# A change to a kernel

A Trainium2 kernel in raw Bass. Each change is traced through the code before it is run; then its result is given, and at the end why.

## The inputs

From the reference program:

~~~python
kernel_name = 'mk_hybrid_d2_jaxref_r8_6a40ac'
~~~

The reference program's inputs, by name, type and shape:

~~~text
L0_attn_a_x: float32 [1, 2048, 128]
L0_attn_a_W_r: float32 [128, 128]
L0_attn_a_W_k: float32 [128, 128]
L0_attn_a_W_v: float32 [128, 128]
L0_attn_a_W_w: float32 [128, 128]
L0_attn_a_W_o: float32 [128, 128]
L0_attn_a_u: float32 [16, 8]
L0_attn_a_tm_r: float32 [128]
L0_attn_a_tm_k: float32 [128]
L0_attn_a_tm_v: float32 [128]
L0_attn_a_tm_w: float32 [128]
L0_attn_a_ln_w: float32 [8]
L0_attn_a_ln_b: float32 [8]
L0_attn_b_W_qkv: float32 [384, 128]
L0_attn_b_W_out: float32 [128, 128]
L0_ffn_Wg: float32 [128, 8]
L0_ffn_bg: float32 [8]
L0_ffn_W1: float32 [8, 128, 256]
L0_ffn_b1: float32 [8, 256]
L0_ffn_W2: float32 [8, 256, 128]
L0_ffn_b2: float32 [8, 128]
L1_attn_a_W_q: float32 [128, 128]
L1_attn_a_W_k: float32 [128, 128]
L1_attn_a_W_v: float32 [128, 128]
L1_attn_a_b_q: float32 [128]
L1_attn_a_b_k: float32 [128]
L1_attn_a_b_v: float32 [128]
L1_attn_b_wq: float32 [128, 1024]
L1_attn_b_wk_down: float32 [128, 64]
L1_attn_b_wv_down: float32 [128, 64]
L1_attn_b_wk_up: float32 [32, 128]
L1_attn_b_wv_up: float32 [32, 128]
L1_attn_b_wo: float32 [1024, 128]
L1_ffn_W1: float32 [128, 512]
L1_ffn_b1: float32 [512]
L1_ffn_W2: float32 [512, 128]
L1_ffn_b2: float32 [128]
L1_ffn_ln_gamma: float32 [128]
L1_ffn_ln_beta: float32 [128]
L1_ffn_Wr: float32 [128, 8]
L1_ffn_br: float32 [8]
~~~

## The kernel

This version passes the check below. Parts that the changes do not touch are left out, as marked.

~~~python
from contextlib import ExitStack
import numpy as np
import concourse.bass as bass
from concourse import mybir
F32 = mybir.dt.float32
BF16 = mybir.dt.bfloat16
I32 = mybir.dt.int32
ALU = mybir.AluOpType
ACT = mybir.ActivationFunctionType
AX = mybir.AxisListType
RADD = bass.bass_isa.ReduceOp.add
P = 128
T = 2048
NT = T // P
CH = 512
NC = T // CH
TPC = CH // P
MASKED = -1.0e30
LOWEST = -3.0e38
class Stage:
    next_ln = None
    tiles_ahead = 0
    def sync(self, sp):
        pass
    def gpsimd(self, g):
        pass
    def tensor(self, pe):
        pass
    def scalar(self, s):
        pass
    def vector(self, v):
        pass
# ... lines 33 to 36 left out
class Chain:
    def __init__(self, eng, sem, base=0):
        self.eng, self.sem, self.base, self.n = eng, sem, base, 0
    def mark(self, ins):
        self.n += 1
        return ins.then_inc(self.sem, 1)
    def wait(self):
        self.eng.wait_ge(self.sem, self.base + self.n)
    def __call__(self, ins):
        self.mark(ins)
        self.wait()
class Kernel:
    def __init__(self, nc, ctx, dram):
        self.nc, self.ctx, self.d = nc, ctx, dram
        self.n_sem = 0
        sb = self.sb
        self.X = sb("X", [P, NT, P])
        self.H = sb("H", [P, NT, P])
        self.HT = sb("HT", [P, 1 + T])
        self.cst = sb("cst", [P, CST_COLS])
        self.gates = sb("gates", [P, NT, 8])
        self.experts_mem = ExpertsMemory(self)
        self.causal_mem = CausalMemory(self)
        self.router_mem = RouterMemory(self)
        self.ident = self.cst[:, 0:P]
# ... lines 62 to 67 stand in the diff
        self.identb = sb("identb", [P, P], BF16)
        self.onesb = sb("onesb", [P, P], BF16)
        self.zerosb = sb("zerosb", [P, 2], BF16)
        self.eps = sb("eps", [P, 1])
        self.PS = ctx.enter_context(nc.psum_tensor("PS", [P, 8, CH], F32))
    def sb(self, name, shape, dt=F32, ctx=None):
        return (ctx or self.ctx).enter_context(self.nc.sbuf_tensor("sb_" + name, shape, dt))
    def sem(self, name):
        self.n_sem += 1
# ... lines 77 to 83 stand in the diff
        self.mv = k.sb("mv", [P, NT, 2])
        self.sd = k.sb("sd", [P, NT])
        self.rstd = k.sb("rstd", [P, NT])
        self.uses = 0
        self.moments = k.sem("ln_moments")
        self.deviation = k.sem("ln_deviation")
        self.normed = k.sem("ln_normed")
        self.turned = k.sem("ln_turned")
        self.ready = k.sem("ln_ready")
        self.steps = k.sem("ln_steps")
class ExpertsMemory:
    def __init__(self, k):
        self.hid = [k.sem(f"hid{b}") for b in range(4)]
        self.hid_used = [k.sem(f"hid_used{b}") for b in range(4)]
        self.out = [k.sem(f"expert{b}") for b in range(2)]
        self.out_used = [k.sem(f"expert_used{b}") for b in range(2)]
        self.ready = k.sem("experts_ready")
        self.hid_count = self.out_count = self.ready_count = 0
class CausalMemory:
    def __init__(self, k):
        self.first = [k.sem(f"first{h}") for h in range(2)]
        self.filled = k.sem("filled")
        self.constants = k.sem("constants")
        self.vproj = k.sem("vproj")
        self.values = k.sem("values")
        self.rests = k.sem("rests")
        self.rounded = k.sem("rounded")
        self.uses = self.first_count = self.constant_count = self.rest_count = self.rounded_count = 0
class RouterMemory:
    def __init__(self, k):
        self.logits = k.sem("logits")
        self.read = k.sem("logits_read")
        self.shifted = k.sem("logits_shifted")
        self.exps = k.sem("router_exps")
        self.steps = k.sem("router_steps")
        self.uses = self.step_count = 0
        self.p = k.sb("rt_p", [P, NT, 8])
        self.a = k.sb("rt_a", [P, NT, 1])
        self.left = k.sb("rt_left", [P, NT, 8])
        self.sel = k.sb("rt_sel", [P, 2, NT, 8])
class LayerNorm(Stage):
    def __init__(self, k, src, dst, dst_t, src_ready, gamma=None, beta=None, banks=(0, 1, 2, 3)):
        self.k, self.src, self.dst, self.dst_t = k, src, dst, dst_t
        self.src_ready, self.gamma, self.beta, self.banks = src_ready, gamma, beta, banks
        self.mem = k.ln_mem
        self.use = self.mem.uses
        self.mem.uses += 1
        self.ready = self.mem.ready
        self.ahead = 0
    def statistics(self, v, n, tiles):
        for i in range(tiles):
            v.bn_stats(self.mem.stats[:, bass.ds(n + i, 1), :], self.src[:, bass.ds(n + i, 1), :]) \
                .then_inc(self.mem.steps, 1)
    def chunk_ready(self, c):
        return self.use * NC + c + 1
    @property
    def all_ready(self):
        return self.use * NC + NC
    def vector(self, v):
        m, first = self.mem, self.use * (NT + 1)
# ... lines 144 to 159 left out
    def tensor(self, pe):
        for c in range(NC):
            if self.banks[c] in self.banks[:c]:
                pe.wait_ge(self.ready, self.chunk_ready(c - 2))
            pe.wait_ge(self.mem.normed, self.chunk_ready(c))
            for i in range(TPC):
                ins = pe.transpose(self.k.PS[:, self.banks[c], i * P:(i + 1) * P], self.dst[:, c * TPC + i, :],
                                   self.k.ident)
            ins.then_inc(self.mem.turned, 1)
    def scalar(self, s):
# ... lines 170 to 172 left out
        for c in range(NC):
            s.wait_ge(m.turned, self.chunk_ready(c))
            out = self.dst_t[:, 1 + c * CH:1 + (c + 1) * CH]
            if self.gamma is None:
                s.activation(out, self.k.bank(self.banks[c]), ACT.Copy).then_inc(m.ready, 1)
            else:
                s.activation(out, self.k.bank(self.banks[c]), ACT.Identity, bias=self.beta,
                             scale=self.gamma).then_inc(m.ready, 1)
class Setup(Stage):
    STEPS = 13
    def __init__(self, k):
        self.k = k
        sb = k.sb
# ... lines 186 to 190 left out
        self.steps = k.sem("setup_steps")
        self.ready = k.sem("setup_ready")
        self.zeroed = k.sem("setup_zeroed")
# ... lines 194 to 210 left out
        k.woutT = sb("woutT", [P, 4, P])
        k.bv = sb("bv", [P, P])
# ... lines 213 to 218 stand in the diff
        sb = lambda n, sh, dt=F32: self.k.sb(n, sh, dt, ctx)
        self.k.wT = sb("wT", [P, 5, P])
        self.k.wvrep = sb("wvrep", [P, 8, P])
        self.rows = sb("rows", [32, P])
# ... lines 223 to 276 left out
    def sync(self, sp):
        sp.dma_start(self.k.X[:, :, :], self.k.d["L0_attn_a_x"][0].rearrange("(n p) d -> p n d", p=P)) \
            .then_inc(self.loaded_x, 16)
        early, rest = self.loads()
        for dst, src in early:
            sp.dma_start(dst, src).then_inc(self.loaded, 16)
        for dst, src in rest:
            sp.dma_start(dst, src).then_inc(self.loaded_rest, 16)
    def gpsimd(self, g):
        k = self.k
        g.memset(k.eps[:, :], 1e-5).then_inc(self.zeroed, 1)
        g.memset(k.onesb[:, :], 1.0).then_inc(self.zeroed, 1)
        g.memset(k.zerosb[:, :], 0.0).then_inc(self.zeroed, 1)
        g.memset(self.wpad[:, :, :, :], 0.0).then_inc(self.zeroed, 1)
        g.memset(k.HT[:, 0:1], 0.0).then_inc(self.zeroed, 1)
    def tensor(self, pe):
        k = self.k
        pe.wait_ge(self.loaded, self.n_loaded)
        for i in range(4):
            ins = pe.transpose(k.PS[:, 4, i * P:(i + 1) * P], self.wraw[:, i, :], k.ident)
        ins.then_inc(self.turned[0], 1)
        pe.transpose(k.PS[:, 5, 0:P], self.wraw[:, 4, :], k.ident)
        pe.transpose(k.PS[:, 5, P:P + 32], self.rows[:, :], k.cst[0:32, 0:32]).then_inc(self.turned[1], 1)
    def scalar(self, s):
        s.wait_ge(self.zeroed, self.n_zeroed)
    def copies(self, v):
        k, ch = self.k, Chain(v, self.steps)
# ... lines 304 to 316 left out
        v.sem_inc(self.ready, 1)
class SetupCopies(Stage):
    def __init__(self, k):
        self.k = k
    def vector(self, v):
        self.k.setup.copies(v)
class LaterWeights(Stage):
    def __init__(self, k):
        self.k, self.setup = k, k.setup
        self.turned = self.setup.turned
        self.copied = [k.sem(f"later_copied{i}") for i in range(2)]
        self.ready = k.sem("later_ready")
# ... lines 329 to 334 left out
    def gpsimd(self, g):
        k, s = self.k, self.setup
        g.wait_ge(s.loaded_rest, s.n_rest)
        g.wait_ge(s.loaded, s.n_loaded)
        g.wait_ge(s.zeroed, s.n_zeroed)
        g.tensor_copy(s.wpad[:, :, :, 0:8], s.wraw[:, 8, :].rearrange("p (g j d) -> p g j d", g=4, j=4)) \
            .then_inc(self.ready, 1)
# ... lines 342 to 352 stand in the diff
                pe.wait_ge(self.copied[n % 2], n // 2)
            for i, a in enumerate(ins_):
# ... lines 355 to 371 left out
    def scalar(self, act):
        k, s = self.k, self.setup
        n = 0
        for _, out in self.groups():
# ... lines 376 to 381 left out
        act.activation(s.wkupT[:, :], k.PS[:, 4, 0:32], ACT.Copy).then_inc(self.copied[0], 1)
        act.activation(s.wvupT[:, :], k.PS[:, 4, 32:64], ACT.Copy).then_inc(self.copied[0], 1)
# ... lines 384 to 389 left out
    def vector(self, v):
        k, s, ch = self.k, self.setup, Chain(v, self.setup.steps, self.setup.STEPS)
        v.wait_ge(s.loaded_rest, s.n_rest)
        split_rows(ch, v, s.row0[:, :, :], s.rowr[:, :, :], s.rowb[:, :, :], k.seed0[:, :, :], k)
        v.wait_ge(self.copied[0], 1)
        for i in range(2):
            for a in range(2):
                ch(v.tensor_copy(k.wqkvT[:, 3 + i, :].rearrange("p (m a) -> p m a", a=2)[:, :, a:a + 1],
                                 k.wqkvT[:, i, :].rearrange("p (m a) -> p m a", a=2)[:, :, 1 - a:2 - a]))
# ... lines 399 to 408 left out
class Perturb:
    def __init__(self, k):
        self.k = k
        sb = k.sb
        self.steps = k.sem("perturb_steps")
        self.ready = k.sem("perturb_ready")
# ... lines 415 to 434 left out
        ch = Chain(g, self.steps)
# ... lines 436 to 476 left out
        ch = Chain(g, self.steps)
# ... lines 478 to 500 left out
        ch = Chain(v, self.rows_split)
# ... lines 502 to 504 left out
    def __init__(self, perturb):
        self.perturb = perturb
    def gpsimd(self, g):
        self.perturb.gpsimd(g)
        g.wait_ge(self.perturb.ready, 16)
    def vector(self, v):
        self.perturb.split_b2(v)
class Rwkv(Stage):
    STEPS0, STEPS = 4, 7
    tiles_ahead = NT - TPC
    def __init__(self, k, ht, ln):
        self.k, self.ht, self.ln = k, ht, ln
        s = lambda n: k.sem("rwkv_" + n)
        self.mixed = s("mixed")
        self.projected = s("projected")
# ... lines 520 to 537 left out
        self.ready = s("ready")
        self.steps = s("steps")
        self.zeroed = s("zeroed")
    def alloc(self, ctx):
        sb = lambda n, sh: self.k.sb("rw_" + n, sh, ctx=ctx)
# ... lines 543 to 631 left out
        ch = Chain(v, self.steps, (NC - 1) * self.STEPS + self.STEPS0)
# ... lines 633 to 670 left out
    def gpsimd(self, g):
        def turn(c):
            for j in range(8):
                b = j % 2
                g.wait_ge(self.taken, c * 5 + 2)
                g.wait_ge(self.vrep_used[b], c * 4 + j // 2 + 1)
                g.wait_ge(self.kv_used[b], c * 4 + j // 2)
                g.tensor_tensor(self.kvj[:, b, :], self.kk[:, :], self.vj[:, b, :], ALU.mult).then_inc(self.kv[b], 1)
        each(g, NC, turn)
# ... lines 680 to 730 left out
    tiles_ahead = NT - TPC
    def __init__(self, k, name, ht, ln, router, w1, w2, b1, seed, func, experts, tiles,
                 needs=(), between=()):
        self.k, self.name, self.ht, self.ln, self.router = k, name, ht, ln, router
# ... lines 735 to 738 left out
        self.hid, self.hid_used, self.out, self.out_used, self.ready = m.hid, m.hid_used, m.out, m.out_used, m.ready
# ... lines 740 to 743 left out
    def alloc(self, ctx):
        self.g = self.k.sb(self.name + "_hidden", [P, 2, self.M, CH], ctx=ctx)
    def tensor(self, pe):
        k, E, M = self.k, self.E, self.M
        uses = E * M // 4
# ... lines 749 to 751 left out
        for sem, val in self.needs:
# ... lines 753 to 788 left out
        uses = E * M // 4
        for sem, val in self.needs:
# ... lines 791 to 828 left out
    def x_ready(self, c):
        return [(self.ready, self.ready0 + c + 1)]
class Router(Stage):
    def __init__(self, k, name, ht, ln, w, bias, top2):
        self.k, self.ht, self.ln, self.w, self.bias, self.top2 = k, ht, ln, w, bias, top2
        m = k.router_mem
        self.logits, self.shifted, self.exps, self.steps, self.read = m.logits, m.shifted, m.exps, m.steps, m.read
        self.nth, self.step0 = m.uses + 1, m.step_count
        m.uses += 1
        m.step_count += 22 if top2 else 6
    def tensor(self, pe):
        k = self.k
        pe.wait_ge(self.ln.ready, self.ln.all_ready)
        for n in range(NT):
            ins = pe.matmul(k.PS[:, 7, n * 8:(n + 1) * 8], self.ht[:, 1 + n * P:1 + (n + 1) * P], self.w,
                            start=True, stop=True)
        ins.then_inc(self.logits, 1)
    def scalar(self, s):
        m = self.k.router_mem
        s.wait_ge(self.shifted, self.nth)
        s.activation(m.p[:, :, :], m.p[:, :, :], ACT.Exp, scale=0.2 if self.top2 else 1.0).then_inc(self.exps, 1)
# ... lines 850 to 852 left out
        k, m, ch = self.k, self.k.router_mem, Chain(v, self.steps, self.step0)
# ... lines 854 to 889 left out
class CausalHeads(Stage):
    tiles_ahead = NT - TPC
    R = 3
    AHEAD = 3
    def __init__(self, k, name, ln, quads, sources, blocks, rows, kheads, value_w, vheads, vdim, scale, wout,
                 scratch, rotate, summed, rate):
        self.k, self.name, self.ln, self.NQ = k, name, ln, quads
        self.sources, self.blocks, self.rows, self.kheads = sources, blocks, rows, kheads
        self.value_w, self.vheads, self.vdim, self.scale = value_w, vheads, vdim, scale
        self.wout, self.scratch, self.rotate, self.summed = wout, scratch, rotate, summed
        self.rate = rate
        self.NP = 1 + max(b[0] for b in blocks[0])
        s = lambda n: k.sem(name + "_" + n)
        if rotate:
            self.table = s("table")
        self.projected = s("projected")
        self.split = s("split")
        self.stored = [s(f"stored{i}") for i in range(len(sources))]
        self.steps = s("steps")
        m, ns = k.causal_mem, len(sources)
        self.first, self.filled, self.constants = m.first, m.filled, m.constants
        self.vproj, self.values, self.rests, self.rounded = m.vproj, m.values, m.rests, m.rounded
        self.use, self.first0, self.constants0 = m.uses, m.first_count, m.constant_count
# ... lines 913 to 926 left out
        self.ring_full = [s(f"ring_full{b}") for b in range(self.R)]
        self.ring_free = [s(f"ring_free{b}") for b in range(self.R)]
        self.maxima = s("maxima")
        self.max_rows = [s(f"max_rows{b}") for b in range(2)]
        self.scores = [s(f"scores{p}") for p in range(2)]
        self.exps = [s(f"exps{p}") for p in range(2)]
        self.weighted = s("weighted")
        self.moved = s("moved")
        self.normed = s("normed")
        self.ready = s("ready")
        self.units = [(c, kj) for c in range(NC) for kj in range((c + 1) * TPC)]
        self.plan = self.make_plan()
    def alloc(self, ctx):
        sb = lambda n, sh, dt=F32: self.k.sb(self.name + "_" + n, sh, dt, ctx)
        self.Q = sb("Q", [P, 2, 4, self.NP, T], BF16)
        self.K = sb("K", [P, 2, self.kheads, self.NP, T], BF16)
        self.vcols = self.vdim + (0 if self.summed else 1)
        self.V = sb("V", [P, NT, self.vheads, self.vcols])
        self.acc = sb("acc", [P, 4, CH]) if self.summed else None
        self.mp = sb("mp", [P, 2, NC, 4, TPC])
        self.neg = sb("neg", [P, 2, 4, TPC])
        self.negp = sb("negp", [P, 2, 4, 3, TPC], BF16)
        self.negT = sb("negT", [3 * 4 * TPC, 2, P], BF16)
        self.O = sb("O", [P, 2, CH])
        self.On = sb("On", [P, 2, CH])
        self.rec = sb("rec", [P, CH])
        self.sums = None if self.summed else sb("sums", [P, 4 * CH // P])
# ... lines 954 to 962 left out
    def chunk_maxima(self, g, c):
        items = []
        for i in range(TPC):
            for kc in range(c + 1):
                share = 1 if kc < c else TPC // (i + 1)
                items += [("max", g, c, i, kc, tuple(range(j, j + share))) for j in range(0, 4, share)]
        return items
    def make_plan(self):
        n = len(self.units)
        total = self.NQ * n
        items, due = [], []
# ... lines 974 to 977 left out
        def wanted(u):
            late = max(min(d, np.ceil(d - self.rate * max(0, first - self.AHEAD - u))) for first, d in due)
            steady = (due[-1][1] - start) * u / (due[-1][0] - self.AHEAD)
            return int(min(len(items), max(late, start + steady)))
        start = 0
        start = wanted(0)
        steps = [[] for _ in range(total + 7)]
        turn_at = dict((d, (i // NC, i % NC)) for i, (u, d) in enumerate(due))
        up_front, pending = [], []
        done = 0
# ... lines 988 to 998 left out
        relays = []
# ... lines 1000 to 1010 left out
        plan = [(None, it) for it in up_front]
        for u, mine in enumerate(steps):
# ... lines 1013 to 1027 left out
    def unit(self, u):
        g, i = divmod(u, len(self.units))
        c, kj = self.units[i]
        q0 = max(0, kj - c * TPC) * P
        return g, c, kj, q0
# ... lines 1033 to 1056 left out
        ring = 0
        for u, item in self.plan:
# ... lines 1059 to 1070 left out
        k, kind = self.k, item[0]
# ... lines 1072 to 1106 left out
        _, g, c = item
# ... lines 1108 to 1118 left out
        g, c, kj, q0 = self.unit(u)
# ... lines 1120 to 1137 left out
        g, c, kj, q0 = self.unit(u)
        n = self.chunk(g, c)
        last = (c + 1) * TPC - 1
# ... lines 1141 to 1178 left out
        total = self.NQ * len(self.units)
# ... lines 1180 to 1208 left out
    def gpsimd(self, g):
        if not self.summed:
            return
        for u in range(self.NQ * len(self.units)):
            self.add_weights(g, u, 0, slice(0, 3))
    def add_weights(self, eng, u, who, heads):
        quad, c, kj, q0 = self.unit(u)
# ... lines 1216 to 1223 left out
        new, acc = self.PT[:, u % 2, heads, q0:CH], self.acc[:, heads, q0:CH]
# ... lines 1225 to 1233 left out
        k, ch, ns = self.k, Chain(v, self.steps), len(self.sources)
# ... lines 1235 to 1265 left out
        ring = 0
        for u, item in self.plan:
# ... lines 1268 to 1285 left out
    def dve_item(self, v, ch, item, bank, ring):
        k, kind = self.k, item[0]
        b, uses = self.ring_bank(ring)
        free = self.ring_free[b]
        if kind == "max":
# ... lines 1291 to 1296 left out
            if (i, kc, heads[-1]) == (TPC - 1, c, 3):
# ... lines 1298 to 1302 left out
                ch(v.tensor_reduce(neg, self.mp[:, n % 2, 0:c + 1, :, :].rearrange("p k j i -> p j i k"), AX.X, ALU.max,
                                   negate=True))
# ... lines 1305 to 1310 left out
        elif kind == "turn":
            _, g, c = item
# ... lines 1313 to 1316 left out
        elif kind == "sum":
            _, g, c = item
# ... lines 1319 to 1331 left out
        else:
            _, g, c = item
            xc = k.X[:, c * TPC:(c + 1) * TPC, :]
# ... lines 1335 to 1340 left out
    def x_ready(self, c):
        return [(self.ready, c + 1)]
# ... lines 1343 to 1361 left out
    def sync(self, sp):
        ns = len(self.sources)
        heads, rows = self.shape
        sp.wait_ge(self.ln.mem.moments, self.ln.use + 1)
        if self.rotate:
            sp.dma_start(self.tab[:, :, :], self.k.d["rotation"]).then_inc(self.table, 16)
        for c in range(NC):
            cols = slice(c * CH, (c + 1) * CH)
            for i, (w, partner) in enumerate(self.sources):
                sp.wait_ge(self.split, c * ns + i + 1)
                for part in range(3):
                    d = rows // 3
                    sp.dma_start(self.scratch[i, :, part * d:(part + 1) * d, cols],
                                 self.parts[:, i, part, :]).then_inc(self.stored[i], 16)
        for sem in self.stored:
            sp.wait_ge(sem, 16 * self.split_dmas * NC)
        sp.wait_ge(self.constants, self.constants0 + self.n_constants)
        self.load_stacks(sp, 1, slice(0, T), self.stacked[1])
        for u, item in self.plan:
            if item[0] == "turn":
                _, g, c = item
                if c == NC - 1 and 2 <= g + 1 < self.NQ:
                    sp.wait_ge(self.weighted, g * len(self.units))
                    self.load_stacks(sp, g + 1, slice(0, T), self.stacked[(g + 1) % 2])
                n = self.chunk(g, c)
                b, uses = self.ring_bank(self.turned_at(g, c))
                sp.wait_ge(self.ring_free[b], uses + 1)
                for j in range(4):
                    sp.dma_start(self.Q[self.rows:self.rows + 3, g % 2, j, 0, c * CH:(c + 1) * CH],
                                 self.negT[3 * TPC * j:3 * TPC * (j + 1), n % 2, :]).then_inc(self.max_rows[n % 2], 16)
            elif item[0] in ("sums", "reciprocals"):
                n = self.chunk(*item[1:])
                rows = self.O[self.vdim::32, n % 2, :]
                if item[0] == "sums":
                    sp.wait_ge(self.moved, n + 1)
                    sp.dma_start(self.sums[:, :], rows).then_inc(self.sums_in, 16)
# ... lines 1398 to 1403 stand in the diff
        self.k, self.name, self.ln = k, name, ln
        s = lambda n: k.sem(name + "_" + n)
        self.projected = s("projected")
        self.q_ready = s("q_ready")
        self.k_ready = s("k_ready")
        self.vproj = s("vproj")
        self.values = s("values")
        self.tile = s("tile")
        self.scores = s("scores")
        self.maxima = s("maxima")
        self.exps = s("exps")
        self.turned = s("turned")
        self.moved = s("moved")
        self.weighted = s("weighted")
        self.added = s("added")
        self.steps = s("steps")
        self.scale = float(P ** -0.5)
    def alloc(self, ctx):
# ... lines 1422 to 1431 left out
    def tensor(self, pe):
        k = self.k
        pe.wait_ge(self.ln.ready, self.ln.all_ready)
        def turn(c):
# ... lines 1436 to 1452 left out
        def scores(i, b):
# ... lines 1454 to 1477 left out
        def turn(t):
# ... lines 1479 to 1486 left out
    def scalar(self, s):
        k = self.k
        def turn(c):
# ... lines 1490 to 1496 left out
        def exps(i, b):
# ... lines 1498 to 1512 left out
        def turn(t):
# ... lines 1514 to 1523 left out
    def vector(self, v):
        k = self.k
        def turn(c):
# ... lines 1527 to 1536 left out
        def maxima(i, b, first=0):
            v.wait_ge(self.scores, i + 1)
            v.tensor_reduce(self.neg[:, b:b + 1], k.PS[:, 0:NC, :].rearrange("p c n -> p (c n)"), AX.X, ALU.max,
                            negate=True).then_inc(self.steps, 1)
# ... lines 1541 to 1543 left out
        def add(i, b, later=True):
# ... lines 1545 to 1551 left out
            v.scalar_tensor_tensor(xi, k.PS[:, 6 + b, 0:P], self.rec[:, b:b + 1], xi, ALU.mult, ALU.add) \
                .then_inc(self.added, 1)
        maxima(0, 0, first=1)
        def turn(t, later):
# ... lines 1556 to 1565 left out
        if self.next_ln:
            v.wait_ge(self.added, i)
            self.next_ln.statistics(v, i - 1, 1)
        v.wait_ge(self.weighted, i + 1)
        v.reciprocal(self.rec[:, 1:2], self.sum[:, 1:2]).then_inc(self.steps, 1)
        v.wait_ge(self.steps, 2 * NT)
        v.scalar_tensor_tensor(k.X[:, i, :], k.PS[:, 7, 0:P], self.rec[:, 1:2], k.X[:, i, :], ALU.mult, ALU.add) \
            .then_inc(self.added, 1)
    def x_ready(self, c):
        return [(self.added, (c + 1) * TPC)]
CST_ORDER = N_CST * P
CST_COLS = N_CST * P + 8
def constants():
# ... lines 1579 to 1581 left out
    same = (r[:, None] // 8 == r[None, :] // 8).astype(np.float32)
    c[:, P:2 * P] = same
    c[:, 2 * P:3 * P] = same / 8
    c[:, 3 * P:4 * P] = (r[:, None] // 32 == r[None, :] // 32) & (r[:, None] % 32 == 8)
    c[:, 4 * P:5 * P] = 1.0
    for j in range(8):
# ... lines 1588 to 1593 stand in the diff
    freqs = (np.float32(1.0) / np.float32(10000.0) ** (np.arange(0, 8, 2, dtype=np.float32) / np.float32(8))) \
        .astype(np.float32)
    ang = np.outer(freqs, np.arange(T, dtype=np.float32)).astype(np.float32)
    p = np.arange(P)
    a = ang[(p % 8) // 2]
    sign = np.where(p % 2 == 0, -1.0, 1.0).astype(np.float32)[:, None]
# ... lines 1600 to 1607 left out
def build(nc, d, upto=8, start=0):
    with ExitStack() as ctx:
# ... lines 1610 to 1613 left out
        x_ready = lambda c: [(k.setup.loaded_x, 16)]
        def norm():
            ln = LayerNorm(k, k.X, k.H, k.HT, x_ready)
# ... lines 1617 to 1622 left out
        def experts0(name):
            ln = norm()
# ... lines 1625 to 1631 left out
        def rope_attention():
            ln = norm()
# ... lines 1634 to 1642 left out
        def rwkv():
            stages.append(k.setup)
            ln = norm()
# ... lines 1646 to 1655 left out
        def full_attention():
            ln = norm()
# ... lines 1658 to 1662 left out
        def experts1(name, first):
            with ExitStack() as arena:
                ln = norm()
# ... lines 1666 to 1672 left out
                e = Experts(k, name, k.HT, ln, r, lambda e, m: k.w1[:, e, m * P:(m + 1) * P],
                            lambda e, m: k.w1b[:, e, m, :], lambda e, m: k.b1[:, e, m:m + 1], k.seed1,
                            ACT.Gelu_apprx_tanh, 2, 4, needs=[(perturb.rows_split, 8), (perturb.ready, 16)],
                            between=[inner, r])
                e.alloc(arena)
            stages.append(e)
# ... lines 1679 to 1689 stand in the diff
            return a.x_ready
        makers = [rwkv, lambda: experts0("moe1"), rope_attention, lambda: experts0("moe2"), full_attention,
                  lambda: experts1("ffn1", True), latent_attention, lambda: experts1("ffn2", int(start) == 7)]
        for make in makers[start:int(upto)]:
            x_ready = make()
# ... lines 1695 to 1698 left out
        def _(sp):
            for s in stages:
                s.sync(sp)
            for c in range(NC):
                for sem, val in x_ready(c):
                    sp.wait_ge(sem, val)
                sp.dma_start(out[:, c * TPC:(c + 1) * TPC, :], k.X[:, c * TPC:(c + 1) * TPC, :]) \
                    .then_inc(stored, 16)
            sp.wait_ge(stored, 16 * NC)
        @block.gpsimd
        def _(g):
# ... lines 1710 to 1712 left out
        def _(pe):
# ... lines 1714 to 1716 left out
        def _(act):
# ... lines 1718 to 1720 left out
        def _(v):
            for s in stages:
                s.vector(v)
# ... lines 1724 to 1730 stand in the diff
    nc = bacc.Bacc("TRN2", target_bir_lowering=False, num_devices=1)
    arrays = {f"in_{n}": np.ascontiguousarray(inputs[n]) for n in INPUTS}
    arrays["in_const"] = constants()
    arrays["in_rotation"] = rotation()
    d = {n[3:]: nc.dram_tensor(n, a.shape, F32, kind="ExternalInput").ap() for n, a in arrays.items()}
    d["out"] = nc.dram_tensor("out", (1, T, P), F32, kind="ExternalOutput").ap()
# ... lines 1737 to 1740 left out
~~~

## The check

Each version is built for the chip and then run in the instruction-level simulator with its race detector on. The run must end, and the outputs must be finite and agree with the reference within bounds. A version can fail by a data race, a semaphore race, a deadlock, NaN or inf, wrong values, a read of memory that it has not written, or a refusal by the build. The simulator fills memory that was never written with NaN and refuses most reads of bytes that still belong to an earlier tile.

## Change 1, to the kernel above

~~~diff
--- before.py
+++ after.py
@@ -62,6 +62,7 @@
         self.group_sum = self.cst[:, P:2 * P]
         self.group_mean = self.cst[:, 2 * P:3 * P]
         self.den_rope = self.cst[:, 3 * P:4 * P]
+        self.den_strip = self.cst[:, 15 * P:16 * P]
         self.ones_col = self.cst[:, 4 * P:4 * P + 32]
         self.mask_qk = sb("mask_qk", [P, P], BF16)
         self.mask_kq = sb("mask_kq", [P, P], BF16)
@@ -77,7 +78,7 @@
         return self.ctx.enter_context(self.nc.semaphore(name))
     def bank(self, b, cols=CH):
         return self.PS[:, b, 0:cols]
-N_CST = 5 + 8 + 2
+N_CST = 5 + 8 + 2 + 1
 class NormMemory:
     def __init__(self, k):
         self.stats = k.sb("stats", [P, NT, 6])
@@ -213,6 +214,7 @@
         k.w3 = sb("w3", [P, 3, P])
         k.wkv = sb("wkv", [P, 2, 64])
         k.wc = sb("wc", [P, 8, 32])
+        k.wkrep = sb("wkrep", [P, 2, 4, 32])
         k.wy = sb("wy", [P, 2, P])
         self.n_zeroed = 5
     def alloc(self, ctx):
@@ -342,11 +344,14 @@
         g.tensor_copy(k.identb[:, :], k.ident).then_inc(self.ready, 1)
         g.tensor_copy(k.mask_qk[:, :], k.cst[:, (5 + 8) * P:(6 + 8) * P]).then_inc(self.ready, 1)
         g.tensor_copy(k.mask_kq[:, :], k.cst[:, (6 + 8) * P:(7 + 8) * P]).then_inc(self.ready, 1)
+        for i in range(2):
+            g.tensor_copy(k.wkrep[:, i, :, :], k.wkv[:, 0, 32 * i:32 * i + 32].rearrange("p (a l) -> p a l", a=1)
+                          .broadcast_to([P, 4, 32])).then_inc(self.ready, 1)
     def tensor(self, pe):
         k, s = self.k, self.setup
         pe.wait_ge(s.loaded_rest, s.n_rest)
         pe.wait_ge(s.ready, 1)
-        pe.wait_ge(self.ready, 4)
+        pe.wait_ge(self.ready, 6)
         n = 0
         for ins_, _ in self.groups():
             if n >= 2:
@@ -1398,6 +1403,418 @@
                 else:
                     sp.wait_ge(self.inverted, n + 1)
                     sp.dma_start(rows, self.rec[:, 0:4 * CH // P]).then_inc(self.sums_out, 16)
+class StripHeads(Stage):
+    tiles_ahead = NT - TPC
+    R = 3
+    AHEAD = 3
+    PTS = 3
+    NQ = 2
+    D = 32
+    def __init__(self, k, name, ln, rate):
+        self.k, self.name, self.ln, self.rate = k, name, ln, rate
+        s = lambda n: k.sem(name + "_" + n)
+        self.projected = s("projected")
+        self.q_taken = s("q_taken")
+        self.k_taken = s("k_taken")
+        self.vproj = s("vproj")
+        self.values = s("values")
+        self.zeroed = s("zeroed")
+        self.steps = s("steps")
+        self.ring_full = [s(f"ring_full{b}") for b in range(self.R)]
+        self.ring_free = [s(f"ring_free{b}") for b in range(self.R)]
+        self.negated = s("negated")
+        self.pool_steps = s("pool_steps")
+        self.neg_split = s("neg_split")
+        self.scores = [s(f"scores{p}") for p in range(2)]
+        self.exps = [s(f"exps{p}") for p in range(2)]
+        self.weighted = s("weighted")
+        self.added = s("added")
+        self.moved = s("moved")
+        self.summed = s("summed")
+        self.sums_in = s("sums_in")
+        self.inverted = s("inverted")
+        self.sums_out = s("sums_out")
+        self.normed = s("normed")
+        self.ready = s("ready")
+        self.scale = float(P ** -0.5)
+        self.seq = [(c, g) for c in range(NC) for g in range(self.NQ)]
+        self.units = [(n, kj) for n, (c, g) in enumerate(self.seq) for kj in range((c + 1) * TPC)]
+        self.first = [self.units.index((n, 0)) for n in range(len(self.seq))] + [len(self.units)]
+        self.plan = self.make_plan()
+        self.ring = [it for u, it in self.plan if u is None]
+    def alloc(self, ctx):
+        sb = lambda n, sh, dt=F32: self.k.sb(self.name + "_" + n, sh, dt, ctx)
+        self.Q = sb("Q", [P, self.NQ, T])
+        self.K = sb("K", [P, self.NQ, T])
+        self.V = sb("V", [P, NT, self.NQ, self.D])
+        self.PT = sb("PT", [P, self.PTS, 4, CH])
+        self.acc = sb("acc", [P, 2, 4, CH])
+        self.mp = sb("mp", [P, 2, TPC, 4, NC])
+        self.neg = sb("neg", [P, 2, TPC, 4])
+        self.rest = sb("rest", [P, 2, TPC, 4])
+        self.negp = sb("negp", [P, 2, TPC, P], BF16)
+        self.negT = sb("negT", [P, 2, CH], BF16)
+        self.O = sb("O", [P, 2, CH])
+        self.On = sb("On", [P, 2, CH])
+        self.S = sb("S", [P, 2, CH])
+        self.sums = sb("sums", [P, 4 * CH // P])
+        self.rec = sb("rec", [P, 4 * CH // P])
+    def pe_sums(self, kj):
+        return kj % 3 == 0
+    def chunk_maxima(self, n):
+        c, g = self.seq[n]
+        return [("max", n, i, kc, j) for i in range(TPC) for kc in range(c + 1) for j in (2, 3, 0, 1)]
+    def make_plan(self):
+        total, last = len(self.units), len(self.seq)
+        items, due = [], []
+        for n in range(last):
+            items += self.chunk_maxima(n)
+            due.append((self.first[n], len(items)))
+        def wanted(u):
+            late = max(min(d, np.ceil(d - self.rate * max(0, first - self.AHEAD - u))) for first, d in due)
+            return int(min(len(items), max(late, 0)))
+        ends = dict((d, n) for n, (u, d) in enumerate(due))
+        steps = [[] for _ in range(total + 10)]
+        rests = [[] for _ in range(total + 10)]
+        relays = [[] for _ in range(total + 10)]
+        up_front, done = [], wanted(0)
+        for it in items[:done]:
+            up_front.append(it)
+        assert done >= due[0][1]
+        at = 0
+        for n in range(last):
+            if due[n][1] <= done:
+                at = n + 1
+        turn_after = [0] * last
+        for u in range(total):
+            while done < wanted(u + 1):
+                steps[u].append(items[done])
+                done += 1
+                if done in ends:
+                    turn_after[ends[done]] = u + 1
+        for n in range(at, last):
+            rests[min(max(turn_after[n], self.first[n - 1]), self.first[n] - 1)].append(("turn", n))
+        for n in range(last):
+            end = self.first[n + 1] - 1
+            rests[end + 2].append(("sum", n))
+            relays[end + 5].append(("reciprocals", n))
+            rests[end + 7].append(("den", n))
+            rests[end + 8].append(("out", n))
+        plan = [(None, it) for it in up_front]
+        for n in range(at):
+            plan.append((-1, ("split", n)))
+            plan.append((None, ("turn", n)))
+        ring = lambda part: [(None, it) for it in part]
+        for u in range(total + 10):
+            mine = steps[u]
+            a, b = (len(mine) + 3) // 4, (len(mine) + 1) // 2
+            if u < total:
+                plan.append((u, "scores0"))
+            plan += ring(mine[:a])
+            if u < total:
+                plan.append((u, "scores1"))
+            plan += ring(mine[a:b])
+            if 1 <= u <= total:
+                if self.pe_sums(self.units[u - 1][1]):
+                    plan.append((None, ("part", u - 1)))
+                plan.append((u - 1, "weighted"))
+            plan += [(u, it) for it in relays[u]]
+            plan += ring(mine[b:])
+            for it in rests[u]:
+                if it[0] == "turn":
+                    plan.append((u, ("split", it[1])))
+                plan.append((None, it))
+        return plan
+    def bank_of(self, ring):
+        return ring % self.R, ring // self.R
+    def unit(self, u):
+        n, kj = self.units[u]
+        c, g = self.seq[n]
+        return n, c, g, kj, max(0, kj - c * TPC) * P
+    def filled(self, eng, item):
+        b, uses = self.bank_of(self.ring.index(item))
+        eng.wait_ge(self.ring_full[b], uses + 1)
+    def emptied(self, eng, item):
+        b, uses = self.bank_of(self.ring.index(item))
+        eng.wait_ge(self.ring_free[b], uses + 1)
+    def tensor(self, pe):
+        k = self.k
+        for c in range(NC):
+            pe.wait_ge(self.ln.ready, self.ln.chunk_ready(c))
+            if c >= 2:
+                pe.wait_ge(self.q_taken, self.NQ * (c - 1))
+                pe.wait_ge(self.k_taken, self.NQ * (c - 1))
+            h = k.HT[:, 1 + c * CH:1 + (c + 1) * CH]
+            for g in range(self.NQ):
+                w = k.wc[:, 4 * g:4 * g + 4, :].rearrange("p h l -> p (h l)")
+                pe.matmul(k.bank(4 * (c % 2) + g), w, h, start=True, stop=True).then_inc(self.projected, 1)
+            for g in range(self.NQ):
+                w = k.wkrep[:, g, :, :].rearrange("p j l -> p (j l)")
+                pe.matmul(k.bank(4 * (c % 2) + 2 + g), w, h, start=True, stop=True).then_inc(self.projected, 1)
+        pe.wait_ge(self.q_taken, self.NQ * (NC - 1))
+        for n in range(NT):
+            at = n % 8 * 64
+            ins = pe.matmul(k.PS[:, n // 8, at:at + 64], k.HT[:, 1 + n * P:1 + (n + 1) * P], k.wkv[:, 1, :],
+                            start=True, stop=True)
+        ins.then_inc(self.vproj, 1)
+        pe.wait_ge(self.q_taken, self.NQ * NC)
+        pe.wait_ge(self.k_taken, self.NQ * NC)
+        pe.wait_ge(self.values, 1)
+        pe.wait_ge(self.zeroed, 1)
+        ring = 0
+        for u, item in self.plan:
+            if item == "scores0":
+                self.pe_scores(pe, u, 0)
+            elif item == "scores1":
+                self.pe_scores(pe, u, 1)
+            elif item == "weighted":
+                self.pe_weighted(pe, u)
+            elif u is None:
+                b, uses = self.bank_of(ring)
+                if uses:
+                    pe.wait_ge(self.ring_free[b], uses)
+                self.pe_item(pe, item, 5 + b).then_inc(self.ring_full[b], 1)
+                ring += 1
+    def pe_scores(self, pe, u, p):
+        k = self.k
+        n, c, g, kj, q0 = self.unit(u)
+        if p == 0 and kj == 0:
+            self.emptied(pe, ("turn", n))
+        if u:
+            pe.wait_ge(self.exps[p], u)
+        diag = kj >= c * TPC
+        pair = (2 * p, 2 * p + 1)
+        if diag:
+            for j in pair:
+                pe.matmul(k.PS[:, j, q0:q0 + P], k.identb[:, :], k.mask_kq[:, :], start=True, stop=False,
+                          skip_group_check=True)
+        for j in pair:
+            strip = slice(32 * j, 32 * j + 32)
+            pe.matmul(k.PS[:, j, q0:CH], self.K[strip, g, kj * P:(kj + 1) * P],
+                      self.Q[strip, g, c * CH + q0:(c + 1) * CH], start=not diag, stop=False, skip_group_check=True)
+        for j in pair:
+            rows = slice(32 * j, 32 * j + 3)
+            pe.matmul(k.PS[:, j, q0:CH], k.onesb[rows, :], self.negT[rows, n % 2, q0:CH], start=False, stop=True,
+                      skip_group_check=True).then_inc(self.scores[p], 1)
+    def pe_weighted(self, pe, u):
+        k = self.k
+        n, c, g, kj, q0 = self.unit(u)
+        if kj == 0 and n:
+            pe.wait_ge(self.moved, n)
+        for p in range(2):
+            pe.wait_ge(self.exps[p], u + 1)
+        for j in range(4):
+            ins = pe.matmul(k.PS[32 * j:32 * j + 32, 4, q0:CH], self.V[:, kj, g, :], self.PT[:, u % self.PTS, j, q0:CH],
+                            start=(kj == 0), stop=(kj == (c + 1) * TPC - 1))
+        ins.then_inc(self.weighted, 1)
+    def pe_item(self, pe, item, bank):
+        k, kind = self.k, item[0]
+        if kind == "max":
+            _, n, i, kc, j = item
+            c, g = self.seq[n]
+            strip = slice(32 * j, 32 * j + 32)
+            w = CH if kc < c else (i + 1) * P
+            q0 = c * CH + i * P
+            if kc == c:
+                pe.matmul(k.PS[:, bank, w - P:w], k.identb[:, :], k.mask_qk[:, :], start=True, stop=False,
+                          skip_group_check=True)
+            return pe.matmul(k.PS[:, bank, 0:w], self.Q[strip, g, q0:q0 + P], self.K[strip, g, kc * CH:kc * CH + w],
+                             start=kc < c, stop=True, skip_group_check=True)
+        if kind == "turn":
+            n = item[1]
+            pe.wait_ge(self.neg_split, n + 1)
+            for i in range(TPC):
+                ins = pe.transpose(k.PS[:, bank, :].bitcast(BF16)[:, i * P:(i + 1) * P], self.negp[:, n % 2, i, :],
+                                   k.identb[:, :])
+            return ins
+        if kind == "part":
+            u = item[1]
+            n, c, g, kj, q0 = self.unit(u)
+            for p in range(2):
+                pe.wait_ge(self.exps[p], u + 1)
+            for j in range(4):
+                ins = pe.matmul(k.PS[32 * j:32 * j + 32, bank, q0:CH], k.ones_col, self.PT[:, u % self.PTS, j, q0:CH],
+                                start=True, stop=True)
+            return ins
+        n = item[1]
+        c, g = self.seq[n]
+        if kind == "sum":
+            pe.wait_ge(self.added, self.pool_adds(self.first[n + 1]))
+            for j in range(4):
+                ins = pe.matmul(k.PS[32 * j:32 * j + 32, bank, self.acc0(c):CH], k.ones_col,
+                                self.acc[:, n % 2, j, self.acc0(c):CH], start=True, stop=True)
+            return ins
+        if kind == "den":
+            pe.wait_ge(self.sums_out, 16 * (n + 1))
+            return pe.matmul(k.bank(bank), k.den_strip, self.S[:, n % 2, :], start=True, stop=True)
+        pe.wait_ge(self.normed, n + 1)
+        for i in range(TPC):
+            ins = pe.matmul(k.PS[:, bank, i * P:(i + 1) * P], self.On[:, n % 2, i * P:(i + 1) * P], k.wy[:, g, :],
+                            start=True, stop=True)
+        return ins
+    def acc0(self, c):
+        return P if c == 0 else 0
+    def pool_adds(self, u):
+        return sum(not self.pe_sums(kj) for _, kj in self.units[:u])
+    def scalar(self, s):
+        k = self.k
+        for c in range(NC):
+            for g in range(self.NQ):
+                s.wait_ge(self.projected, 2 * self.NQ * c + g + 1)
+                s.activation(self.Q[:, g, c * CH:(c + 1) * CH], k.bank(4 * (c % 2) + g), ACT.Copy) \
+                    .then_inc(self.q_taken, 1)
+        s.wait_ge(self.vproj, 1)
+        s.activation(self.V[:, :, :, :].rearrange("p n g d -> p (n g d)"), k.PS[:, 0:2, :].rearrange("p b n -> p (b n)"),
+                     ACT.Copy).then_inc(self.values, 1)
+        total, ring = len(self.units), 0
+        for u, item in self.plan:
+            if item == "scores1":
+                self.act_exps(s, u)
+                n, kj = self.units[u]
+                if kj == 0 and n:
+                    self.act_move(s, n - 1)
+            elif u is None:
+                if item[0] == "turn":
+                    b, uses = self.bank_of(ring)
+                    s.wait_ge(self.ring_full[b], uses + 1)
+                    s.activation(self.negT[:, item[1] % 2, :], k.PS[:, 5 + b, :].bitcast(BF16)[:, 0:CH], ACT.Copy) \
+                        .then_inc(self.ring_free[b], 1)
+                ring += 1
+        self.act_move(s, len(self.seq) - 1)
+    def act_exps(self, s, u):
+        k = self.k
+        n, c, g, kj, q0 = self.unit(u)
+        if u >= self.PTS:
+            s.wait_ge(self.weighted, u - self.PTS + 1)
+            s.wait_ge(self.added, self.pool_adds(u - self.PTS + 1))
+        for p in range(2):
+            s.wait_ge(self.scores[p], 2 * (u + 1))
+            s.activation(self.PT[:, u % self.PTS, 2 * p:2 * p + 2, q0:CH], k.PS[:, 2 * p:2 * p + 2, q0:CH], ACT.Exp,
+                         scale=self.scale).then_inc(self.exps[p], 1)
+    def act_move(self, s, n):
+        s.wait_ge(self.weighted, self.first[n + 1])
+        if n >= 2:
+            s.wait_ge(self.normed, n - 1)
+        s.activation(self.O[:, n % 2, :], self.k.bank(4), ACT.Copy).then_inc(self.moved, 1)
+    def gpsimd(self, g):
+        g.wait_ge(self.ln.ready, self.ln.all_ready)
+        g.memset(self.negp[:, :, :, :], 0.0).then_inc(self.zeroed, 1)
+        ch = Chain(g, self.pool_steps)
+        for u, item in self.plan:
+            if item == "weighted":
+                self.pool_add(g, u)
+            elif item[0] == "split" and u is not None:
+                self.pool_split(g, ch, item[1])
+    def pool_add(self, g, u):
+        n, c, quad, kj, q0 = self.unit(u)
+        if self.pe_sums(kj):
+            return
+        if kj == 1 and n >= 2:
+            self.filled(g, ("sum", n - 2))
+        if self.pool_adds(u):
+            g.wait_ge(self.added, self.pool_adds(u))
+        for p in range(2):
+            g.wait_ge(self.exps[p], u + 1)
+        new, acc = self.PT[:, u % self.PTS, :, q0:CH], self.acc[:, n % 2, :, q0:CH]
+        if kj == 1:
+            g.tensor_copy(acc, new).then_inc(self.added, 1)
+        else:
+            g.tensor_tensor(acc, acc, new, ALU.add).then_inc(self.added, 1)
+    def pool_split(self, g, ch, n):
+        part = lambda r: self.negp[:, n % 2, :, :].rearrange("p i (j r) -> p i j r", r=32)[:, :, :, r]
+        neg, rest = self.neg[:, n % 2, :, :], self.rest[:, n % 2, :, :]
+        g.wait_ge(self.zeroed, 1)
+        g.wait_ge(self.negated, n + 1)
+        if n >= 2:
+            self.filled(g, ("turn", n - 2))
+        ch(g.tensor_copy(part(0), neg))
+        ch(g.tensor_tensor(rest, neg, part(0), ALU.subtract))
+        ch(g.tensor_copy(part(1), rest))
+        g.tensor_tensor(part(2), rest, part(1), ALU.subtract).then_inc(self.neg_split, 1)
+    def vector(self, v):
+        k = self.k
+        for c in range(NC):
+            for g in range(self.NQ):
+                v.wait_ge(self.projected, 2 * self.NQ * c + self.NQ + g + 1)
+                v.tensor_copy(self.K[:, g, c * CH:(c + 1) * CH], k.bank(4 * (c % 2) + 2 + g)).then_inc(self.k_taken, 1)
+        ring = 0
+        for u, item in self.plan:
+            if u is None:
+                b, uses = self.bank_of(ring)
+                if item[0] != "turn":
+                    v.wait_ge(self.ring_full[b], uses + 1)
+                    self.dve_item(v, item, 5 + b, ring)
+                ring += 1
+            elif item[0] == "reciprocals":
+                n = item[1]
+                v.wait_ge(self.sums_in, 16 * (n + 1))
+                if n:
+                    v.wait_ge(self.sums_out, 16 * n)
+                v.reciprocal(self.rec[:, :], self.sums[:, :]).then_inc(self.inverted, 1)
+    def dve_item(self, v, item, bank, ring):
+        k, kind = self.k, item[0]
+        b, uses = self.bank_of(ring)
+        free = self.ring_free[b]
+        if kind == "max":
+            _, n, i, kc, j = item
+            c, g = self.seq[n]
+            w = CH if kc < c else (i + 1) * P
+            v.tensor_reduce(self.mp[:, n % 2, i, j:j + 1, kc], k.PS[:, bank, 0:w], AX.X, ALU.max).then_inc(free, 1)
+            if (i, kc, j) == (TPC - 1, c, 1):
+                for back in range(self.R):
+                    bb, used = self.bank_of(ring - back)
+                    v.wait_ge(self.ring_free[bb], used + 1)
+                if n >= 2:
+                    v.wait_ge(self.neg_split, n - 1)
+                v.tensor_reduce(self.neg[:, n % 2, :, :], self.mp[:, n % 2, :, :, 0:c + 1], AX.X, ALU.max, negate=True) \
+                    .then_inc(self.negated, 1)
+            return
+        if kind == "part":
+            n, c, g, kj, q0 = self.unit(item[1])
+            if kj == 0:
+                if n >= 2:
+                    self.filled(v, ("den", n - 2))
+                v.tensor_copy(self.S[:, n % 2, :], k.bank(bank)).then_inc(free, 1)
+            else:
+                self.emptied(v, ("part", item[1] - 3))
+                v.tensor_tensor(self.S[:, n % 2, q0:CH], self.S[:, n % 2, q0:CH], k.PS[:, bank, q0:CH], ALU.add) \
+                    .then_inc(free, 1)
+            return
+        n = item[1]
+        c, g = self.seq[n]
+        if kind == "sum":
+            a0, kjs = self.acc0(c), range((c + 1) * TPC)
+            self.emptied(v, ("part", self.first[n] + max(kj for kj in kjs if self.pe_sums(kj))))
+            v.tensor_tensor(self.S[:, n % 2, a0:CH], self.S[:, n % 2, a0:CH], k.PS[:, bank, a0:CH], ALU.add) \
+                .then_inc(free, 1)
+            v.wait_ge(free, uses + 1)
+            v.sem_inc(self.summed, 1)
+        elif kind == "den":
+            v.wait_ge(self.moved, n + 1)
+            if n >= 2:
+                self.filled(v, ("out", n - 2))
+            v.tensor_tensor(self.On[:, n % 2, :], self.O[:, n % 2, :], k.bank(bank), ALU.mult).then_inc(free, 1)
+            v.wait_ge(free, uses + 1)
+            v.sem_inc(self.normed, 1)
+        else:
+            xc = k.X[:, c * TPC:(c + 1) * TPC, :]
+            v.tensor_tensor(xc, xc, k.bank(bank).rearrange("p (n d) -> p n d", n=TPC), ALU.add).then_inc(free, 1)
+            if g == self.NQ - 1:
+                v.wait_ge(free, uses + 1)
+                v.sem_inc(self.ready, 1)
+                if c < NC - 1 and self.next_ln:
+                    self.next_ln.statistics(v, c * TPC, TPC)
+    def x_ready(self, c):
+        return [(self.ready, c + 1)]
+    def sync(self, sp):
+        for u, item in self.plan:
+            if u is not None and item[0] == "reciprocals":
+                n = item[1]
+                rows = self.S[0::32, n % 2, :]
+                sp.wait_ge(self.summed, n + 1)
+                sp.dma_start(self.sums[:, :], rows).then_inc(self.sums_in, 16)
+                sp.wait_ge(self.inverted, n + 1)
+                sp.dma_start(rows, self.rec[:, :]).then_inc(self.sums_out, 16)
 class FullHead(Stage):
     tiles_ahead = NT - 1
     def __init__(self, k, name, ln):
@@ -1588,6 +2005,7 @@
         c[:, (5 + j) * P:(6 + j) * P] = same * (r[None, :] % 8 == j)
     c[:, 13 * P:14 * P] = np.where(r[None, :] > r[:, None], MASKED, 0.0)
     c[:, 14 * P:15 * P] = np.where(r[:, None] > r[None, :], MASKED, 0.0)
+    c[:, 15 * P:16 * P] = (r[:, None] // 32 == r[None, :] // 32) & (r[:, None] % 32 == 0)
     c[:, CST_ORDER:] = 8 - np.arange(8)
     return c
 def rotation():
@@ -1679,11 +2097,7 @@
             return e.x_ready
         def latent_attention():
             ln = norm()
-            qb = [(0, 0, 0, 2), (0, 64, 0, 1), (1, 0, 0, 3)]
-            kb = [(0, 0, 0, 1), (0, 32, 0, 2), (1, 0, 2, 1), (1, 32, 1, 1), (1, 64, 0, 1)]
-            sources = [(k.wc[:, 4 * g:4 * g + 4, :].rearrange("p h l -> p (h l)"), None) for g in range(2)]
-            a = CausalHeads(k, "latent", ln, 2, sources + [(k.wkv[:, :, :].rearrange("p a l -> p (a l)"), None)], (qb, kb), 96, 1,
-                            k.wkv[:, 1, :], 2, 32, float(P ** -0.5), k.wy, d["latent_parts"], False, True, 4.5)
+            a = StripHeads(k, "latent", ln, 5.0)
             with ExitStack() as arena:
                 a.alloc(arena)
             stages.append(a)
@@ -1724,7 +2138,6 @@
 def scratch(nc, d):
     d["b2_scratch"] = nc.dram_tensor("b2_scratch", (2 * P,), F32).ap()
     d["rope_parts"] = nc.dram_tensor("rope_parts", (2, 16, 3 * 8, T), BF16).ap()
-    d["latent_parts"] = nc.dram_tensor("latent_parts", (3, 4, 3 * 32, T), BF16).ap()
 def kernel(**inputs):
     import concourse.bacc as bacc
     from concourse.bass_utils import run_bass_kernel_spmd
~~~

### Trace

1. The hunks, in the order of the diff:
- `den_strip` names `cst` columns 1920 to 2047.
- `N_CST` goes from 15 to 16.
- `wkrep` [P,2,4,32] is allocated.
- Two gpsimd copies fill `wkrep`, and the PE wait on `LaterWeights.ready` goes from 4 to 6.
- `StripHeads` is new: projections in banks 0-7, scores in 0-3, weighted output in 4, a ring of three in 5-7, buffers Q/K/V/PT/acc/mp/neg/negp/negT/O/On/S, and its own semaphores.
- `constants()` writes block 15.
- `latent_attention` builds `StripHeads`, and `latent_parts` is dropped.

2. Constants. `CST_ORDER = N_CST * P` becomes 2048, and the order row is `c[:, CST_ORDER:]`, 8 columns. Block 15 is written by `c[:, 15 * P:16 * P] = ...` before that. `den_strip` picks row 32j for every output row of strip j, which matches `rows = self.S[0::32, ...]`. Closed.

3. `wkrep`. The earlier visible increments on `LaterWeights.ready` are wpad, identb, mask_qk and mask_kq, which are 4. Two copies make 6, and `pe.wait_ge(self.ready, 6)` matches. The source `wkv` must be loaded under `loaded` or `loaded_rest`, and gpsimd waits for both. The load list is left out.

4. Projection banks. For c=0 the PE waits `self.ln.chunk_ready(0)` and writes banks 0, 1, 2, 3. `norm()` prints `LayerNorm(k, k.X, k.H, k.HT, x_ready)`, whose default banks are (0,1,2,3). Is the ScalarE copy of normalized chunk 1 from bank 1 ordered before the g=1 matmul? The wait covers chunk 0 only, so with those banks nothing printed orders it. The lines of `norm()` after the constructor are left out and could change `banks`, so this is a possible race that depends on them. The c=2 reuse waits `q_taken` 2 and `k_taken` 2. The value projections in banks 0 and 1 wait `q_taken` 6, past chunk 2. Those close.

5. Accumulation. On a diagonal max item, the mask matmul has `start=True` on w-P:w and the product has `start=False` on 0:w. The Trainium skill's PSUM page says the first flag clears the bits of the whole bank on the quadrants the matmul writes, and a later write without it adds where the bit is set and overwrites elsewhere. The mask is therefore added and the other columns are overwritten. The score banks work the same way. The `ones_col` matmuls write separate quadrants, each started on its own. `negp` is zeroed before any transpose, by `g.wait_ge(self.zeroed, 1)` and the PE's wait. Closed.

6. Unit numbers. `seq` has 8 entries. Lengths are 4, 4, 8, 8, 12, 12, 16, 16, so `first` = 0, 4, 8, 16, 24, 36, 48, 64, 80. Cumulative maxima are 16, 32, 64, 96, 144, 192, 256, 320. With rate 5, `wanted(0)` takes the largest of 16, 27, 39, 31, 39, 27, 31, 15, which is 39. So `at` = 2, and turns 0 and 1 come up front. The up-front pool entries carry u = -1, which is not None, so `pool_split` runs for them. Turn n=2 falls no later than index 7, before unit 8. Closed.

7. PT reuse. At u=3 the ScalarE waits `weighted` 1 and `added` pool_adds(1) = 0; unit 0 has kj=0, so the pool skips it. Its reader is the `part` matmul, issued before weighted 0 on the PE; matmuls complete in order by the TensorE page. Closed.

8. Late items. For n=0, `end` = first[1]-1 = 3. Sum 0 is in `rests[5]`, reciprocals 0 in `relays[8]`, den 0 in `rests[10]`, out 0 in `rests[11]`. For n=1, `end` = 7: sum 1 is in `rests[9]` and den 1 in `rests[14]`.

9. Reuse of `S`. A `part` item with kj=0 runs `self.filled(v, ("den", n - 2))` when n is at least 2. Is den n-2 earlier in the plan? Unit 8 is (n=2, kj=0). Its part is appended while u=9, by `if 1 <= u <= total` with u-1 = 8. Den 0 is appended in `rests[10]`, the following step. The wait therefore names a ring item later than the one VectorE is handling.

10. Can the PE reach den 0 anyway? `wanted` at 9, 10 and 11 is 84, 89 and 94 (n=4: 144 - 5*max(0, 21-u)), so steps 9 and 10 hold five maxima each. In step 9, a = 2 and b = 3, so three maxima precede the part. After the part the ring carries two maxima and sum 1, then five maxima of step 10, then den 0. That is eight items between.

11. Call the part's ring index r. The PE fills r+1 and r+2, the maxima, in the other two banks. For r+3, sum 1, the loop runs `pe.wait_ge(self.ring_free[b], uses)` on r's bank, which requires the release of item r. That release is `.then_inc(free, 1)` on `v.tensor_copy(self.S[:, n % 2, :], k.bank(bank))`, after the VectorE wait of step 9. VectorE waits for `ring_full` of den 0, an increment the PE makes only after passing r+3. `ring_full` counts per bank, and den 0's target is its own use number, so an earlier fill cannot meet it.

12. Could another engine release r? ScalarE increments `ring_free` only for `turn` items, and gpsimd never does. VectorE is in program order at the part. The cycle is PE on `ring_free`, VectorE on `ring_full`, and it holds on every schedule.

13. Remaining places. For n=3, first[3] = 16, its part is in step 17, and den 1 is in `rests[14]`, earlier. For n=4, the part is in step 25 and den 2 (end 15) in 22. These are satisfied, so only n=2, with its short predecessors, closes the cycle. The pool wait for sum 0 occurs at unit 9, in step 10, after `rests[5]`. The sums relay for n=0 (`summed`, `sums_in`, `inverted`, `sums_out`) is done by step 8 on VectorE and does not feed the cycle.

14. Weighing. The deadlock of steps 9 to 12 rests wholly on printed lines and is certain. The bank overlap of step 4 would come earlier in the run, but it depends on left-out lines of `norm()`. The forecast is a hang at the first denominator part of the third strip chunk, with the PSUM race as the main alternative.

Verdict before the run: it deadlocks (chance of passing: 4 in 100).

### Result

The version failed with a data race.

~~~text
PsumBankConflict: PSUM bank conflict (core 0): PE WRITE(PS) and the earlier Activation READ(PS) both use PSUM bank 1, partitions 0-31, and nothing orders them: the earlier instruction is Activation instruction #749 and engine PE is only synchronized with Activation instructions through #748.
Prior Instruction I-11157 : ACT Activation wait:S[ln_turned]>=30 out=[dt.float32@sb_HT_set+513:[[2049, 128], [1, 512]]] in=[dt.float32@PS_set+512:[[4096, 128], [1, 512]], 0, 1, 0] func=ActivationFunctionType.Copy  update:S[ln_ready]++1
Current Instruction I-6834 :  PE Matmult out=[dt.float32@PS_set+512:[[4096, 128], [1, 512]]] in=[dt.float32@sb_HT_set+1:[[2049, 128], [1, 512]], dt.float32@sb_wc_set+128:[[256, 128], [1, 128]]] start_tensor_calc=True stop_tensor_calc=True tile_size=(128, 128) tile_position=(0, 0)  update:S[latent_projected]++1
~~~

## Trying a fix

Step 4 found it: ScalarE #749, the `ln_turned` >= 30 copy, reads bank 1 while the g=1 projection (`wc` offset 128) writes it; PE is synchronized only through #748. All normalized chunks must precede projection. The deadlock of steps 9 to 12 needs a third `S` slot.

~~~diff
--- before.py
+++ after.py
@@ -1457,5 +1457,5 @@
         self.O = sb("O", [P, 2, CH])
         self.On = sb("On", [P, 2, CH])
-        self.S = sb("S", [P, 2, CH])
+        self.S = sb("S", [P, 3, CH])
         self.sums = sb("sums", [P, 4 * CH // P])
         self.rec = sb("rec", [P, 4 * CH // P])
@@ -1541,5 +1541,5 @@
         k = self.k
         for c in range(NC):
-            pe.wait_ge(self.ln.ready, self.ln.chunk_ready(c))
+            pe.wait_ge(self.ln.ready, self.ln.all_ready)
             if c >= 2:
                 pe.wait_ge(self.q_taken, self.NQ * (c - 1))
@@ -1647,5 +1647,5 @@
         if kind == "den":
             pe.wait_ge(self.sums_out, 16 * (n + 1))
-            return pe.matmul(k.bank(bank), k.den_strip, self.S[:, n % 2, :], start=True, stop=True)
+            return pe.matmul(k.bank(bank), k.den_strip, self.S[:, n % 3, :], start=True, stop=True)
         pe.wait_ge(self.normed, n + 1)
         for i in range(TPC):
@@ -1773,10 +1773,10 @@
             n, c, g, kj, q0 = self.unit(item[1])
             if kj == 0:
-                if n >= 2:
-                    self.filled(v, ("den", n - 2))
-                v.tensor_copy(self.S[:, n % 2, :], k.bank(bank)).then_inc(free, 1)
+                if n >= 3:
+                    self.filled(v, ("den", n - 3))
+                v.tensor_copy(self.S[:, n % 3, :], k.bank(bank)).then_inc(free, 1)
             else:
                 self.emptied(v, ("part", item[1] - 3))
-                v.tensor_tensor(self.S[:, n % 2, q0:CH], self.S[:, n % 2, q0:CH], k.PS[:, bank, q0:CH], ALU.add) \
+                v.tensor_tensor(self.S[:, n % 3, q0:CH], self.S[:, n % 3, q0:CH], k.PS[:, bank, q0:CH], ALU.add) \
                     .then_inc(free, 1)
             return
@@ -1786,5 +1786,5 @@
             a0, kjs = self.acc0(c), range((c + 1) * TPC)
             self.emptied(v, ("part", self.first[n] + max(kj for kj in kjs if self.pe_sums(kj))))
-            v.tensor_tensor(self.S[:, n % 2, a0:CH], self.S[:, n % 2, a0:CH], k.PS[:, bank, a0:CH], ALU.add) \
+            v.tensor_tensor(self.S[:, n % 3, a0:CH], self.S[:, n % 3, a0:CH], k.PS[:, bank, a0:CH], ALU.add) \
                 .then_inc(free, 1)
             v.wait_ge(free, uses + 1)
@@ -1811,5 +1811,5 @@
             if u is not None and item[0] == "reciprocals":
                 n = item[1]
-                rows = self.S[0::32, n % 2, :]
+                rows = self.S[0::32, n % 3, :]
                 sp.wait_ge(self.summed, n + 1)
                 sp.dma_start(self.sums[:, :], rows).then_inc(self.sums_in, 16)
~~~

`all_ready` orders all four ScalarE reads before projection. With three `S` slots, n=2 needs no earlier denominator; n=3 waits in step 17 for den 0 from step 10, and later waits also point backward. The slot adds 2 KiB per partition, likely within the space the former latent stage used. A left-out stage or a further hidden race remains the risk, so passing is likely but not certain. Chance of passing: 77 in 100.

The patched version passed the check.

The run confirms that with both mends the check passes; the patched version was not run on a chip. The wait cures the conflict, giving up the overlap of the first projection with the norm's last copies. "All normalized chunks must precede projection" is too strong: the first matmul, in bank 0, needs chunk 0 only. "needs a third `S` slot" is too: an earlier den 0 would also do. No run tested the `S` hunks alone.

## Why change 1 failed

The deciding rule is the one on PSUM banks: the Trainium skill's PSUM page says that a TensorE write and a ScalarE read on one bank and quadrant at once raise `PSUM_COLLISION`, and the read data can be wrong. Nothing prevents that overlap on a chip, so a chip run is exposed too (not run). What kept the projections of the former `CausalHeads` stage apart from the norm's copies is in left-out lines.

The trace in hindsight. Step 4 had the exact pair, bank 1 and chunk 1, but called it "a possible race that depends on" left-out lines, and step 14 ranked it below the hang. The printed `LayerNorm(k, k.X, k.H, k.HT, x_ready)` passes no banks and the default is printed, which made the race the likelier reading. The projections also precede every ring item, so this fault is met first.

The deadlock of steps 9 to 12 survives a recount. `wanted` gives 84, 89 and 94 at 9, 10 and 11, eight items lie between unit 8's part and den 0, and r+3 needs the release of r. No run shows it: the first stopped at the race, and the patched version had both faults mended at once, with the part waiting for den n-3.

To carry over. When a new stage starts on the first chunk's ready count of the previous norm, list the PSUM banks that the norm's remaining chunks still read and compare them with every bank the stage writes before a wait that covers those reads. Rank such a conflict by where it stands in the run, ahead of a hang in a later loop.
